# Cross-attention block followed by a top-2 mixture-of-experts feed-forward layer

A Trainium2 kernel in Tile, and a series of changes to it. Each change is traced through the code, then its result is given.

The kernel handles 4096 rows as eight groups of 512, and keeps the residual tiles `xs` and the transposed tiles `hT` in SBUF throughout. The attention phase first builds block-diagonal keys `kb`, head-masked values `vb` and an additive mask `mb`. For each group and each 128-column chunk, TensorE then forms scores for four heads at once, VectorE and ScalarE compute the softmax, and TensorE transposes the probabilities and multiplies them by `vb`; the softmax runs one step ahead of the value product. `project` adds the output projection to `xs`, normalises again and writes router `logits`. After the attention pools close, a top-2 router fills `routed`, and a loop over eight experts streams weights through `wpool` and accumulates into `xs`; waits between engines and the reuse of slots follow from the tracked accesses to each tile.

## The inputs

The reference program's inputs, by name, type and shape:

~~~text
x: float32 [2, 2048, 512]
ctx_1024: float32 [2, 77, 512]
mask_SxS2_bk1: bool [2048, 77]
L0_xattn_q_w: float32 [512, 512]
L0_xattn_q_b: float32 [512]
L0_xattn_k_w: float32 [512, 512]
L0_xattn_k_b: float32 [512]
L0_xattn_v_w: float32 [512, 512]
L0_xattn_v_b: float32 [512]
L0_xattn_o_w: float32 [512, 512]
L0_xattn_o_b: float32 [512]
L0_ffn_gate_w: float32 [8, 512]
L0_ffn_gate_up_proj: float32 [8, 512, 1024]
L0_ffn_down_proj: float32 [8, 512, 512]
~~~

## The kernel

This version passes the check below.

~~~python
import math
from contextlib import ExitStack
import concourse.bass as bass
import concourse.tile as tile
from concourse import mybir
from concourse.masks import make_identity
from concourse._compat import with_exitstack
F32 = mybir.dt.float32
U8 = mybir.dt.uint8
AF = mybir.ActivationFunctionType
ALU = mybir.AluOpType
AX = mybir.AxisListType
PSUM = bass.MemoryType.PSUM
P = 128
BATCH, SEQ, DIM = 2, 2048, 512
KEYS = 77
HEADS, HD = 16, 32
HPC = P // HD
NC = DIM // P
KW = HPC * KEYS
ROWS = [(0, 128), (128, 256), (256, KW)]
GT = 4
GROUP = GT * P
NG = BATCH * SEQ // GROUP
GPB = SEQ // GROUP
NE, FF = 8, 512
LN_EPS = 1e-5
EPS = 1e-9
MASKED, LOWEST = -3.0e38, -1.0e38
QT_BUFS, PR_BUFS, PT_BUFS = 6, 3, 4
@with_exitstack
def xattn_moe_kernel(
    ctx: ExitStack,
    tc: tile.TileContext,
    x: bass.AP,
    ctxT: bass.AP,
    mask: bass.AP,
    wqT: bass.AP,
    bq: bass.AP,
    wkT: bass.AP,
    bk: bass.AP,
    wvT: bass.AP,
    bv: bass.AP,
    woT: bass.AP,
    bo: bass.AP,
    wrT: bass.AP,
    wgu: bass.AP,
    wd: bass.AP,
    out: bass.AP,
):
    nc = tc.nc
    xg = x.rearrange("(g p t) d -> g p t d", p=P, t=GT)
    og = out.rearrange("(g p t) d -> g p t d", p=P, t=GT)
    const = ctx.enter_context(tc.tile_pool(name="const", bufs=1))
    xpool = ctx.enter_context(tc.tile_pool(name="xpool", bufs=1))
    hpool = ctx.enter_context(tc.tile_pool(name="hpool", bufs=1))
    ident = const.tile([P, P], F32, name="ident")
    make_identity(nc, ident)
    mhalf = const.tile([P, GT], F32, name="mhalf")
    nc.gpsimd.memset(mhalf, -0.5)
    order = const.tile([P, NE], F32, name="order")
    for e in range(NE):
        nc.gpsimd.memset(order[:, e : e + 1], float(NE - e))
    wr_sb = const.tile([P, NC, NE], F32, name="wr_sb")
    logits = const.tile([P, NG * GT, NE], F32, name="logits")
    routed = const.tile([P, NG * GT, NE], F32, name="routed")
    xs = [xpool.tile([P, GT, DIM], F32, name=f"x{g}") for g in range(NG)]
    hT = [hpool.tile([P, NC, GROUP], F32, name=f"h{g}") for g in range(NG // 2)]
    with ExitStack() as actx:
        ac = actx.enter_context(tc.tile_pool(name="ac", bufs=1, side="right"))
        work = actx.enter_context(tc.tile_pool(name="work", bufs=2, side="right"))
        small = actx.enter_context(tc.tile_pool(name="small", bufs=4, side="right"))
        ps_s = actx.enter_context(tc.tile_pool(name="ps_s", bufs=2, space=PSUM))
        ps_t = actx.enter_context(tc.tile_pool(name="ps_t", bufs=2, space=PSUM))
        ps_m = actx.enter_context(tc.tile_pool(name="ps_m", bufs=2, space=PSUM))
        wq_sb = ac.tile([P, NC, DIM], F32, name="wq_sb")
        bq_sb = ac.tile([P, NC], F32, name="bq_sb")
        bk_sb = ac.tile([P, NC], F32, name="bk_sb")
        bo_sb = ac.tile([P, DIM], F32, name="bo_sb")
        kb = ac.tile([P, NC, BATCH, KW], F32, name="kb")
        vb = ac.tile([P, BATCH, len(ROWS), DIM], F32, name="vb")
        mb = ac.tile([P, GPB * GT, KEYS], F32, name="mb")
        wo_sb = ac.tile([P, NC, DIM], F32, name="wo_sb")
        with tc.tile_pool(name="setup", bufs=1) as setup:
            ctx_sb = setup.tile([P, NC, BATCH * KEYS], F32, name="ctx_sb")
            wk_sb = setup.tile([P, NC, DIM], F32, name="wk_sb")
            wv_sb = setup.tile([P, NC, DIM], F32, name="wv_sb")
            bv_sb = setup.tile([P, DIM], F32, name="bv_sb")
            m8 = setup.tile([P, GPB, GT * KEYS], U8, name="m8")
            rep = setup.tile([P, NC * BATCH, HPC, KEYS], F32, name="rep")
            blk = setup.tile([P, len(ROWS), HPC], F32, name="blk")
            nc.scalar.dma_start(ctx_sb, ctxT.rearrange("(c p) k -> p c k", p=P))
            nc.scalar.dma_start(wk_sb, wkT.rearrange("(c p) o -> p c o", p=P))
            nc.sync.dma_start(xs[0], xg[0])
            nc.sync.dma_start(wq_sb, wqT.rearrange("(c p) o -> p c o", p=P))
            nc.scalar.dma_start(wv_sb, wvT.rearrange("(c p) o -> p c o", p=P))
            nc.gpsimd.dma_start(bq_sb, bq)
            nc.gpsimd.dma_start(bk_sb, bk)
            nc.gpsimd.dma_start(
                m8, mask.rearrange("(g p t) k -> p g (t k)", p=P, t=GT)
            )
            nc.gpsimd.dma_start(bv_sb, bv.partition_broadcast(P))
            nc.gpsimd.dma_start(bo_sb, bo.partition_broadcast(P))
            nc.gpsimd.dma_start(wr_sb, wrT.rearrange("(c p) e -> p c e", p=P))
            nc.sync.dma_start(xs[1], xg[1])
            nc.scalar.dma_start(wo_sb, woT.rearrange("(c p) o -> p c o", p=P))
            for g in range(2, NG):
                nc.sync.dma_start(xs[g], xg[g])
            nc.vector.tensor_scalar(
                mb.rearrange("p a k -> p (a k)"),
                m8.rearrange("p g k -> p (g k)"),
                MASKED,
                None,
                ALU.mult,
            )
            nc.gpsimd.memset(kb, 0.0)
            for c in range(NC):
                pk = ps_m.tile([P, 512], F32, tag="m", name=f"pk{c}")
                for i in range(NC):
                    nc.tensor.matmul(
                        pk[:, : BATCH * KEYS],
                        wk_sb[:, i, c * P : (c + 1) * P],
                        ctx_sb[:, i, :],
                        start=(i == 0),
                        stop=(i == NC - 1),
                    )
                for j in range(HPC):
                    rows = slice(j * HD, (j + 1) * HD)
                    nc.vector.tensor_scalar(
                        kb[rows, c, :, j * KEYS : (j + 1) * KEYS],
                        pk[rows, : BATCH * KEYS].rearrange("p (b k) -> p b k", b=BATCH),
                        bk_sb[rows, c : c + 1],
                        None,
                        ALU.add,
                    )
            nc.vector.tensor_copy(
                rep,
                ctx_sb.rearrange("p c (b k) -> p (c b) k", b=BATCH)
                .unsqueeze(2)
                .to_broadcast([P, NC * BATCH, HPC, KEYS]),
            )
            nc.gpsimd.memset(blk, 1.0)
            for r, (r0, r1) in enumerate(ROWS):
                for base, step in ((r0, -1), (KEYS - 1 - r0, 1)):
                    nc.gpsimd.affine_select(
                        out=blk[:, r, :],
                        in_=blk[:, r, :],
                        compare_op=ALU.is_ge,
                        fill=0.0,
                        base=base,
                        pattern=[[step * KEYS, HPC]],
                        channel_multiplier=-step,
                    )
            repf = rep.rearrange("p (c b) j k -> p c b (j k)", b=BATCH)
            for b in range(BATCH):
                for r, (r0, r1) in enumerate(ROWS):
                    n = r1 - r0
                    pv = ps_m.tile([P, 512], F32, tag="m", name=f"pv{b}_{r}")
                    for i in range(NC):
                        nc.tensor.matmul(
                            pv[:n, :],
                            repf[:, i, b, r0:r1],
                            wv_sb[:, i, :],
                            start=(i == 0),
                            stop=(i == NC - 1),
                        )
                    vt = work.tile([P, DIM], F32, tag="xn", name=f"vt{b}_{r}")
                    nc.vector.tensor_tensor(vt[:n], pv[:n], bv_sb[:n], ALU.add)
                    heads = (
                        blk[:n, r, :]
                        .unsqueeze(1)
                        .unsqueeze(3)
                        .to_broadcast([n, NC, HPC, HD])
                    )
                    nc.vector.tensor_tensor(
                        vb[:n, b, r, :].rearrange("p (c j d) -> p c j d", c=NC, j=HPC),
                        vt[:n].rearrange("p (c j d) -> p c j d", c=NC, j=HPC),
                        heads,
                        ALU.mult,
                    )
        hpool2 = ctx.enter_context(tc.tile_pool(name="hpool2", bufs=1))
        hT += [hpool2.tile([P, NC, GROUP], F32, name=f"h{g}") for g in range(NG // 2, NG)]
        def norm_transposed(g: int, which: str):
            mv = small.tile([P, GT, 2], F32, tag="mv", name=f"mv{which}{g}")
            for t in range(GT):
                st = small.tile([P, 6], F32, tag="st", name=f"st{which}{g}_{t}")
                nc.vector.bn_stats(st, xs[g][:, t, :])
                nc.vector.bn_aggr(mv[:, t, :], st)
            ve = small.tile([P, GT], F32, tag="ve", name=f"ve{which}{g}")
            nc.vector.tensor_scalar(ve, mv[:, :, 1], LN_EPS, None, ALU.add)
            rstd = small.tile([P, GT], F32, tag="rstd", name=f"rstd{which}{g}")
            nc.gpsimd.tensor_tensor(rstd, ve, mhalf, ALU.pow)
            for t in range(GT):
                xn = work.tile([P, DIM], F32, tag="xn", name=f"xn{which}{g}_{t}")
                nc.vector.tensor_scalar(
                    xn,
                    xs[g][:, t, :],
                    mv[:, t, 0:1],
                    rstd[:, t : t + 1],
                    ALU.subtract,
                    ALU.mult,
                )
                pt = ps_m.tile([P, 512], F32, tag="m", name=f"pt{which}{g}_{t}")
                for c in range(NC):
                    nc.tensor.transpose(
                        pt[:, c * P : (c + 1) * P], xn[:, c * P : (c + 1) * P], ident
                    )
                nc.scalar.copy(
                    hT[g][:, :, t * P : (t + 1) * P],
                    pt.rearrange("p (c k) -> p c k", c=NC),
                )
        def queries(g: int):
            norm_transposed(g, "a")
            qT = []
            for c in range(NC):
                qc = work.tile([P, GROUP], F32, tag="qT", name=f"qT{g}_{c}", bufs=QT_BUFS)
                pq = ps_m.tile([P, 512], F32, tag="m", name=f"pq{g}_{c}")
                for i in range(NC):
                    nc.tensor.matmul(
                        pq,
                        wq_sb[:, i, c * P : (c + 1) * P],
                        hT[g][:, i, :],
                        start=(i == 0),
                        stop=(i == NC - 1),
                    )
                nc.scalar.activation(
                    qc, pq, AF.Identity, bias=bq_sb[:, c : c + 1]
                )
                qT.append(qc)
            return qT
        def softmax(g: int, c: int, qT):
            b, q0 = g // GPB, (g % GPB) * GT
            halves = []
            for half in range(2):
                u = f"{g}_{c}_{half}"
                sc = ps_s.tile([P, 2, 512], F32, tag="s", name=f"sc{u}")
                for tt in range(2):
                    t = 2 * half + tt
                    nc.tensor.matmul(
                        sc[:, tt, :KW],
                        qT[c][:, t * P : (t + 1) * P],
                        kb[:, c, b, :],
                        start=True,
                        stop=True,
                    )
                pr = work.tile([P, 2, KW], F32, tag="pr", name=f"pr{u}", bufs=PR_BUFS)
                p3 = pr.rearrange("p t (j k) -> p (t j) k", k=KEYS)
                t0 = q0 + 2 * half
                nc.vector.tensor_tensor(
                    pr.rearrange("p t (j k) -> p t j k", k=KEYS),
                    sc[:, :, :KW].rearrange("p t (j k) -> p t j k", k=KEYS),
                    mb[:, t0 : t0 + 2, :].unsqueeze(2).to_broadcast([P, 2, HPC, KEYS]),
                    ALU.add,
                )
                mx = small.tile([P, 2 * HPC], F32, tag="mx", name=f"mx{u}")
                nc.vector.tensor_reduce(mx, p3, AX.X, ALU.max)
                nc.vector.tensor_scalar(mx, mx, LOWEST, None, ALU.max)
                nc.vector.tensor_tensor(
                    p3,
                    p3,
                    mx.unsqueeze(2).to_broadcast([P, 2 * HPC, KEYS]),
                    ALU.subtract,
                )
                nc.scalar.activation(pr, pr, AF.Exp, scale=1.0 / math.sqrt(HD))
                sm = small.tile([P, 2 * HPC], F32, tag="sm", name=f"sm{u}")
                nc.vector.tensor_reduce(sm, p3, AX.X, ALU.add)
                rs = small.tile([P, 2 * HPC], F32, tag="rs", name=f"rs{u}")
                nc.vector.reciprocal(rs, sm)
                nc.vector.tensor_tensor(
                    p3, p3, rs.unsqueeze(2).to_broadcast([P, 2 * HPC, KEYS]), ALU.mult
                )
                halves.append(pr)
            return halves
        def weighted_values(g: int, c: int, halves):
            b = g // GPB
            pts = []
            for r, (r0, r1) in enumerate(ROWS):
                n = r1 - r0
                pp = ps_t.tile([P, 512], F32, tag="t", name=f"pp{g}_{c}_{r}")
                for t in range(GT):
                    nc.tensor.transpose(
                        pp[:n, t * P : (t + 1) * P], halves[t // 2][:, t % 2, r0:r1], ident
                    )
                pT = work.tile([P, GROUP], F32, tag="pT", name=f"pT{g}_{c}_{r}", bufs=PT_BUFS)
                if r == 1:
                    nc.vector.tensor_copy(pT[:n], pp[:n])
                else:
                    nc.scalar.copy(pT[:n], pp[:n])
                pts.append(pT)
            pa = ps_m.tile([P, 512], F32, tag="m", name=f"pa{g}_{c}")
            for r, (r0, r1) in enumerate(ROWS):
                n = r1 - r0
                nc.tensor.matmul(
                    pa,
                    vb[:n, b, r, c * P : (c + 1) * P],
                    pts[r][:n],
                    start=(r == 0),
                    stop=(r == len(ROWS) - 1),
                )
            nc.scalar.copy(hT[g][:, c, :], pa)
        def project(g: int):
            for t in range(GT):
                po = ps_m.tile([P, 512], F32, tag="m", name=f"po{g}_{t}")
                for c in range(NC):
                    nc.tensor.matmul(
                        po,
                        hT[g][:, c, t * P : (t + 1) * P],
                        wo_sb[:, c, :],
                        start=(c == 0),
                        stop=(c == NC - 1),
                    )
                ao = work.tile([P, DIM], F32, tag="xn", name=f"ao{g}_{t}")
                nc.vector.tensor_tensor(ao, po, bo_sb, ALU.add)
                nc.vector.tensor_tensor(xs[g][:, t, :], xs[g][:, t, :], ao, ALU.add)
            norm_transposed(g, "f")
            pl = ps_m.tile([P, 512], F32, tag="m", name=f"pl{g}")
            for t in range(GT):
                for c in range(NC):
                    nc.tensor.matmul(
                        pl[:, t * NE : (t + 1) * NE],
                        hT[g][:, c, t * P : (t + 1) * P],
                        wr_sb[:, c, :],
                        start=(c == 0),
                        stop=(c == NC - 1),
                    )
            nc.vector.tensor_copy(
                logits[:, g * GT : (g + 1) * GT, :],
                pl[:, : GT * NE].rearrange("p (t e) -> p t e", e=NE),
            )
        qs = {0: queries(0)}
        steps = [(g, c) for g in range(NG) for c in range(NC)]
        halves = softmax(0, 0, qs[0])
        for n, (g, c) in enumerate(steps):
            if c == 1 and g + 1 < NG:
                qs[g + 1] = queries(g + 1)
            ahead = None
            if n + 1 < len(steps):
                ga, ca = steps[n + 1]
                ahead = softmax(ga, ca, qs[ga])
            weighted_values(g, c, halves)
            halves = ahead
            if c == NC - 1:
                project(g)
    wpool = ctx.enter_context(
        tc.tile_pool(name="wpool", bufs=2, side="right", reuse_waits="tile")
    )
    NT = NG * GT
    with tc.tile_pool(name="router", bufs=1) as rp:
        def rt(name):
            return rp.tile([P, NT, NE], F32, name=name)
        def over_experts(ap):
            return ap.unsqueeze(2).to_broadcast([P, NT, NE])
        def reduced(name, src, op):
            o = rp.tile([P, NT], F32, name=name)
            nc.vector.tensor_reduce(o, src, AX.X, op)
            return o
        ordb = order.unsqueeze(1).to_broadcast([P, NT, NE])
        lm = reduced("lm", logits, ALU.max)
        prob = rt("prob")
        nc.vector.tensor_tensor(prob, logits, over_experts(lm), ALU.subtract)
        nc.scalar.activation(prob, prob, AF.Exp)
        ls = reduced("ls", prob, ALU.add)
        lr = rp.tile([P, NT], F32, name="lr")
        nc.vector.reciprocal(lr, ls)
        nc.vector.tensor_tensor(prob, prob, over_experts(lr), ALU.mult)
        def first_max(name, src):
            m = reduced(f"{name}m", src, ALU.max)
            hit = rt(f"{name}h")
            nc.vector.tensor_tensor(hit, src, over_experts(m), ALU.is_equal)
            nc.vector.tensor_tensor(hit, hit, ordb, ALU.mult)
            f = reduced(f"{name}f", hit, ALU.max)
            nc.vector.tensor_tensor(hit, hit, over_experts(f), ALU.is_equal)
            return hit
        h1 = first_max("a", prob)
        rest = rt("rest")
        nc.vector.scalar_tensor_tensor(rest, h1, -2.0, prob, ALU.mult, ALU.add)
        h2 = first_max("b", rest)
        nc.vector.tensor_tensor(h1, h1, h2, ALU.add)
        nc.vector.tensor_tensor(routed, prob, h1, ALU.mult)
        for n in range(2):
            s = reduced(f"s{n}", routed, ALU.add)
            nc.vector.tensor_scalar(s, s, EPS, None, ALU.add)
            sr = rp.tile([P, NT], F32, name=f"sr{n}")
            nc.vector.reciprocal(sr, s)
            nc.vector.tensor_tensor(routed, routed, over_experts(sr), ALU.mult)
    fwork = ctx.enter_context(tc.tile_pool(name="fwork", bufs=2, side="right"))
    ps_g = ctx.enter_context(tc.tile_pool(name="ps_g", bufs=2, space=PSUM))
    ps_u = ctx.enter_context(tc.tile_pool(name="ps_u", bufs=2, space=PSUM))
    ps_o = ctx.enter_context(tc.tile_pool(name="ps_o", bufs=4, space=PSUM))
    NF = FF // P
    for e in range(NE):
        gu_sb = wpool.tile([P, NC, 2 * FF], F32, tag="gu", name=f"gu{e}")
        wd_sb = wpool.tile([P, NF, DIM], F32, tag="wd", name=f"wd{e}")
        nc.sync.dma_start(gu_sb, wgu[e].rearrange("(c p) q -> p c q", p=P))
        nc.sync.dma_start(wd_sb, wd[e].rearrange("(c p) d -> p c d", p=P))
        for g in range(NG):
            act = fwork.tile([P, NF, GROUP], F32, tag="act", name=f"act{e}_{g}")
            for f in range(NF):
                pg = ps_g.tile([P, 512], F32, tag="g", name=f"pg{e}_{g}_{f}")
                pu = ps_u.tile([P, 512], F32, tag="u", name=f"pu{e}_{g}_{f}")
                for dst, off in ((pg, 0), (pu, FF)):
                    for c in range(NC):
                        nc.tensor.matmul(
                            dst,
                            gu_sb[:, c, off + f * P : off + (f + 1) * P],
                            hT[g][:, c, :],
                            start=(c == 0),
                            stop=(c == NC - 1),
                        )
                sg = fwork.tile([P, GROUP], F32, tag="sg", name=f"sg{e}_{g}_{f}")
                nc.scalar.activation(sg, pg, AF.Silu)
                nc.vector.tensor_tensor(act[:, f, :], sg, pu, ALU.mult)
            for t in range(GT):
                po = ps_o.tile([P, 512], F32, tag="o", name=f"eo{e}_{g}_{t}")
                for f in range(NF):
                    nc.tensor.matmul(
                        po,
                        act[:, f, t * P : (t + 1) * P],
                        wd_sb[:, f, :],
                        start=(f == 0),
                        stop=(f == NF - 1),
                    )
                n = g * GT + t
                nc.vector.scalar_tensor_tensor(
                    xs[g][:, t, :],
                    po,
                    routed[:, n, e : e + 1],
                    xs[g][:, t, :],
                    ALU.mult,
                    ALU.add,
                )
            if e == NE - 1:
                nc.sync.dma_start(og[g], xs[g])
def kernel(
    x,
    ctx_1024,
    mask_SxS2_bk1,
    L0_xattn_q_w,
    L0_xattn_q_b,
    L0_xattn_k_w,
    L0_xattn_k_b,
    L0_xattn_v_w,
    L0_xattn_v_b,
    L0_xattn_o_w,
    L0_xattn_o_b,
    L0_ffn_gate_w,
    L0_ffn_gate_up_proj,
    L0_ffn_down_proj,
):
    import numpy as np
    import concourse.bacc as bacc
    from concourse.bass_utils import run_bass_kernel_spmd
    def c(a):
        return np.ascontiguousarray(a)
    def columns(v):
        return c(np.asarray(v).reshape(NC, P).T)
    ins = {
        "x": c(np.asarray(x).reshape(BATCH * SEQ, DIM)),
        "ctxT": c(np.asarray(ctx_1024).reshape(BATCH * KEYS, DIM).T),
        "mask": c(mask_SxS2_bk1),
        "wqT": c(np.asarray(L0_xattn_q_w).T),
        "bq": columns(L0_xattn_q_b),
        "wkT": c(np.asarray(L0_xattn_k_w).T),
        "bk": columns(L0_xattn_k_b),
        "wvT": c(np.asarray(L0_xattn_v_w).T),
        "bv": c(L0_xattn_v_b),
        "woT": c(np.asarray(L0_xattn_o_w).T),
        "bo": c(L0_xattn_o_b),
        "wrT": c(np.asarray(L0_ffn_gate_w).T),
        "wgu": c(L0_ffn_gate_up_proj),
        "wd": c(L0_ffn_down_proj),
    }
    nc = bacc.Bacc("TRN2", target_bir_lowering=False, num_devices=1)
    arrays, args = {}, []
    for name, a in ins.items():
        arrays[f"in_{name}"] = a
        dt = mybir.dt.from_np(a.dtype)
        args.append(nc.dram_tensor(f"in_{name}", a.shape, dt, kind="ExternalInput").ap())
    args.append(nc.dram_tensor("out_0", (BATCH * SEQ, DIM), F32, kind="ExternalOutput").ap())
    with tile.TileContext(nc) as tc:
        xattn_moe_kernel(tc, *args)
    r = run_bass_kernel_spmd(nc, [arrays], core_ids=[0])
    return np.asarray(r.results[0]["out_0"]).reshape(BATCH, SEQ, DIM)
~~~

## The check

Each version is built for the chip and then run in the instruction-level simulator with its race detector on. The run must end, and the outputs must be finite and agree with the reference within bounds. A version can fail by a data race (a PSUM bank conflict among them), a semaphore race, a deadlock, NaN or inf, wrong values, a read of memory that it has not written, or a refusal by the build. The simulator fills memory that was never written with NaN and refuses most reads of bytes that still belong to an earlier tile. Tile gives a tile its slot at its first write; tiles of one tag take their slots in the order in which the code first writes them, while other ready work may be reordered; a deadlock over slots is found when the kernel is built.

## Change 1, to the kernel above

~~~diff
--- before.py
+++ after.py
@@ -27,7 +27,6 @@
 LN_EPS = 1e-5
 EPS = 1e-9
 MASKED, LOWEST = -3.0e38, -1.0e38
-QT_BUFS, PR_BUFS, PT_BUFS = 6, 3, 4
 @with_exitstack
 def xattn_moe_kernel(
     ctx: ExitStack,
@@ -74,13 +73,13 @@
         ps_t = actx.enter_context(tc.tile_pool(name="ps_t", bufs=2, space=PSUM))
         ps_m = actx.enter_context(tc.tile_pool(name="ps_m", bufs=2, space=PSUM))
         wq_sb = ac.tile([P, NC, DIM], F32, name="wq_sb")
+        wo_sb = ac.tile([P, NC, DIM], F32, name="wo_sb")
         bq_sb = ac.tile([P, NC], F32, name="bq_sb")
         bk_sb = ac.tile([P, NC], F32, name="bk_sb")
         bo_sb = ac.tile([P, DIM], F32, name="bo_sb")
         kb = ac.tile([P, NC, BATCH, KW], F32, name="kb")
         vb = ac.tile([P, BATCH, len(ROWS), DIM], F32, name="vb")
         mb = ac.tile([P, GPB * GT, KEYS], F32, name="mb")
-        wo_sb = ac.tile([P, NC, DIM], F32, name="wo_sb")
         with tc.tile_pool(name="setup", bufs=1) as setup:
             ctx_sb = setup.tile([P, NC, BATCH * KEYS], F32, name="ctx_sb")
             wk_sb = setup.tile([P, NC, DIM], F32, name="wk_sb")
@@ -254,7 +253,6 @@
                 )
                 mx = small.tile([P, 2 * HPC], F32, tag="mx", name=f"mx{u}")
                 nc.vector.tensor_reduce(mx, p3, AX.X, ALU.max)
-                nc.vector.tensor_scalar(mx, mx, LOWEST, None, ALU.max)
                 nc.vector.tensor_tensor(
                     p3,
                     p3,
@@ -341,11 +339,8 @@
             halves = ahead
             if c == NC - 1:
                 project(g)
-    wpool = ctx.enter_context(
-        tc.tile_pool(name="wpool", bufs=2, side="right", reuse_waits="tile")
-    )
     NT = NG * GT
-    with tc.tile_pool(name="router", bufs=1) as rp:
+    with tc.tile_pool(name="router", bufs=1, side="right") as rp:
         def rt(name):
             return rp.tile([P, NT, NE], F32, name=name)
         def over_experts(ap):
@@ -383,6 +378,7 @@
             sr = rp.tile([P, NT], F32, name=f"sr{n}")
             nc.vector.reciprocal(sr, s)
             nc.vector.tensor_tensor(routed, routed, over_experts(sr), ALU.mult)
+    wpool = ctx.enter_context(tc.tile_pool(name="wpool", bufs=2, side="right"))
     fwork = ctx.enter_context(tc.tile_pool(name="fwork", bufs=2, side="right"))
     ps_g = ctx.enter_context(tc.tile_pool(name="ps_g", bufs=2, space=PSUM))
     ps_u = ctx.enter_context(tc.tile_pool(name="ps_u", bufs=2, space=PSUM))
@@ -431,6 +427,9 @@
                 )
             if e == NE - 1:
                 nc.sync.dma_start(og[g], xs[g])
+QT_BUFS = 6
+PR_BUFS = 3
+PT_BUFS = 4
 def kernel(
     x,
     ctx_1024,
~~~

The change drops the `LOWEST` clamp on `mx`, allocates `wo_sb` earlier, moves the buffer-count constants below `xattn_moe_kernel`, puts `router` on the right side, and opens `wpool` after it without `reuse_waits="tile"`. Two things are to be checked: whether the unclamped `mx` gives finite, correct softmax rows under `mb`, and whether first writes to `wpool` tiles wait for earlier users of those bytes.

`mb` holds the 0/1 mask times `MASKED`: -3.0e38 for a set key, -0.0 for a clear one, both finite in fp32. A score added to -3.0e38 vanishes in rounding, because fp32 spacing there is about 2e31; added to -0.0 it is unchanged. In a row with a clear key `mx` is a real score, far above `LOWEST`, so the dropped clamp selected nothing. A row without a clear key would have given `sm` 0 and NaN in the kernel at the top, which passes, so there is none. Masked entries enter `AF.Exp` near -5e37 and give 0. In every row the largest entry minus `mx` is 0 and gives 1, so `sm` is at least 1 and `rs` is finite.

`actx` closes before `router` opens, and `router` closes before `wpool` opens. The 48 KiB of `wpool` cover bytes of `ac`, `work` and `router` tiles. Each such tile's release depends on all its accessors, and the first `nc.sync.dma_start` into `gu_sb` or `wd_sb` waits for those releases. With `fwork` the right side needs 68 KiB, less than the 76 KiB held there during attention. `QT_BUFS` and its companions are looked up when the function runs, after the whole module has executed.

Verdict: it passes the check.

Result: the version passed the check.

## Change 2, on top of change 1

This one passes the check and is taken as given; some later changes start from it.

~~~diff
--- before.py
+++ after.py
@@ -456,7 +456,7 @@
     ins = {
         "x": c(np.asarray(x).reshape(BATCH * SEQ, DIM)),
         "ctxT": c(np.asarray(ctx_1024).reshape(BATCH * KEYS, DIM).T),
-        "mask": c(mask_SxS2_bk1),
+        "mask": c(mask_SxS2_bk1).view(np.uint8),
         "wqT": c(np.asarray(L0_xattn_q_w).T),
         "bq": columns(L0_xattn_q_b),
         "wkT": c(np.asarray(L0_xattn_k_w).T),
~~~

## Change 3, on top of change 2

~~~diff
--- before.py
+++ after.py
@@ -26,7 +26,6 @@
 NE, FF = 8, 512
 LN_EPS = 1e-5
 EPS = 1e-9
-MASKED, LOWEST = -3.0e38, -1.0e38
 @with_exitstack
 def xattn_moe_kernel(
     ctx: ExitStack,
@@ -87,7 +86,7 @@
             bv_sb = setup.tile([P, DIM], F32, name="bv_sb")
             m8 = setup.tile([P, GPB, GT * KEYS], U8, name="m8")
             rep = setup.tile([P, NC * BATCH, HPC, KEYS], F32, name="rep")
-            blk = setup.tile([P, len(ROWS), HPC], F32, name="blk")
+            blk = setup.tile([P, len(ROWS), P], F32, name="blk")
             nc.scalar.dma_start(ctx_sb, ctxT.rearrange("(c p) k -> p c k", p=P))
             nc.scalar.dma_start(wk_sb, wkT.rearrange("(c p) o -> p c o", p=P))
             nc.sync.dma_start(xs[0], xg[0])
@@ -108,8 +107,9 @@
             nc.vector.tensor_scalar(
                 mb.rearrange("p a k -> p (a k)"),
                 m8.rearrange("p g k -> p (g k)"),
-                MASKED,
-                None,
+                -3.0e38,
+                3.0e38,
+                ALU.mult,
                 ALU.mult,
             )
             nc.gpsimd.memset(kb, 0.0)
@@ -140,16 +140,25 @@
             )
             nc.gpsimd.memset(blk, 1.0)
             for r, (r0, r1) in enumerate(ROWS):
-                for base, step in ((r0, -1), (KEYS - 1 - r0, 1)):
-                    nc.gpsimd.affine_select(
-                        out=blk[:, r, :],
-                        in_=blk[:, r, :],
-                        compare_op=ALU.is_ge,
-                        fill=0.0,
-                        base=base,
-                        pattern=[[step * KEYS, HPC]],
-                        channel_multiplier=-step,
-                    )
+                b3 = blk[:, r, :].rearrange("p (j d) -> p j d", d=HD)
+                nc.gpsimd.affine_select(
+                    out=b3,
+                    in_=b3,
+                    compare_op=ALU.is_ge,
+                    fill=0.0,
+                    base=r0,
+                    pattern=[[-KEYS, HPC], [0, HD]],
+                    channel_multiplier=1,
+                )
+                nc.gpsimd.affine_select(
+                    out=b3,
+                    in_=b3,
+                    compare_op=ALU.is_ge,
+                    fill=0.0,
+                    base=KEYS - 1 - r0,
+                    pattern=[[KEYS, HPC], [0, HD]],
+                    channel_multiplier=-1,
+                )
             repf = rep.rearrange("p (c b) j k -> p c b (j k)", b=BATCH)
             for b in range(BATCH):
                 for r, (r0, r1) in enumerate(ROWS):
@@ -165,16 +174,10 @@
                         )
                     vt = work.tile([P, DIM], F32, tag="xn", name=f"vt{b}_{r}")
                     nc.vector.tensor_tensor(vt[:n], pv[:n], bv_sb[:n], ALU.add)
-                    heads = (
-                        blk[:n, r, :]
-                        .unsqueeze(1)
-                        .unsqueeze(3)
-                        .to_broadcast([n, NC, HPC, HD])
-                    )
                     nc.vector.tensor_tensor(
-                        vb[:n, b, r, :].rearrange("p (c j d) -> p c j d", c=NC, j=HPC),
-                        vt[:n].rearrange("p (c j d) -> p c j d", c=NC, j=HPC),
-                        heads,
+                        vb[:n, b, r, :].rearrange("p (c d) -> p c d", d=P),
+                        vt[:n].rearrange("p (c d) -> p c d", d=P),
+                        blk[:n, r, :].unsqueeze(1).to_broadcast([n, NC, P]),
                         ALU.mult,
                     )
         hpool2 = ctx.enter_context(tc.tile_pool(name="hpool2", bufs=1))
@@ -210,9 +213,8 @@
                 )
         def queries(g: int):
             norm_transposed(g, "a")
-            qT = []
+            qT = work.tile([P, NC, GROUP], F32, tag="qT", name=f"qT{g}", bufs=QT_BUFS)
             for c in range(NC):
-                qc = work.tile([P, GROUP], F32, tag="qT", name=f"qT{g}_{c}", bufs=QT_BUFS)
                 pq = ps_m.tile([P, 512], F32, tag="m", name=f"pq{g}_{c}")
                 for i in range(NC):
                     nc.tensor.matmul(
@@ -223,9 +225,8 @@
                         stop=(i == NC - 1),
                     )
                 nc.scalar.activation(
-                    qc, pq, AF.Identity, bias=bq_sb[:, c : c + 1]
-                )
-                qT.append(qc)
+                    qT[:, c, :], pq, AF.Identity, bias=bq_sb[:, c : c + 1]
+                )
             return qT
         def softmax(g: int, c: int, qT):
             b, q0 = g // GPB, (g % GPB) * GT
@@ -237,7 +238,7 @@
                     t = 2 * half + tt
                     nc.tensor.matmul(
                         sc[:, tt, :KW],
-                        qT[c][:, t * P : (t + 1) * P],
+                        qT[:, c, t * P : (t + 1) * P],
                         kb[:, c, b, :],
                         start=True,
                         stop=True,
@@ -427,7 +428,7 @@
                 )
             if e == NE - 1:
                 nc.sync.dma_start(og[g], xs[g])
-QT_BUFS = 6
+QT_BUFS = 2
 PR_BUFS = 3
 PT_BUFS = 4
 def kernel(
~~~

The change removes `MASKED` and `LOWEST`, scales the mask by two constants in turn, widens `blk` to a full head-by-column mask, and keeps each group's queries in one `qT` tile with two buffers. Two things are to be checked: whether the `work` pool with the new `qT` fits in SBUF beside `hpool2` and the other open pools, and whether subtracting `mx` from `pr` never yields NaN.

`setup` opens while `const`, `xpool`, `hpool`, `ac`, `work` and `small` are open. Per partition, before padding, these take 2,736, 65,536, 32,768, 45,536, 36,064 and 736 bytes. The `work` figure is `xn` 4,096, `qT` 2 × 8,192, `pr` 7,392 and `pT` 8,192; the new `qT` takes 16 KiB where six 2 KiB slots took 12. The sum is 183,376. The Trainium skill's page "SBUF — State Buffer" gives about 208 KiB usable, 212,992 bytes, so at most 29,616 remain. `setup` asks for 2,464 + 8,192 + 8,192 + 2,048 + 1,232 + 9,856 + 1,536 = 33,520, with `blk` grown from 48 bytes to 1,536. It does not fit. `hpool2`, at 32,768, is too large for that space as well, but it opens only after `setup` closes.

`mb` carries a second fault: -3.0e38 × 3.0e38 overflows fp32, so masked keys become -inf, and a fully masked row would subtract -inf from -inf. That needs execution. Pools are placed while the kernel is built, so the space for `setup` is missed first.

Verdict: the build refuses it.

Result: the version was refused by the build.

~~~text
ValueError: Not enough space for pool "setup" with 32.75 kb per partition, max_allocated=0 in MemoryType.SB. There was 28.5625 kb per partition left
  Pool allocated at kernel.py:82
  line 481, in kernel: xattn_moe_kernel(tc, *args)
~~~

## Change 4, on top of change 1

~~~diff
--- before.py
+++ after.py
@@ -253,6 +253,7 @@
                 )
                 mx = small.tile([P, 2 * HPC], F32, tag="mx", name=f"mx{u}")
                 nc.vector.tensor_reduce(mx, p3, AX.X, ALU.max)
+                nc.vector.tensor_scalar(mx, mx, LOWEST, None, ALU.max)
                 nc.vector.tensor_tensor(
                     p3,
                     p3,
~~~

The change adds a `tensor_scalar` that raises `mx` in place to at least `LOWEST` between the row maximum and the subtraction. Two things are to be checked: whether the in-place write of `mx` is ordered after the `tensor_reduce` and before the broadcast read, and whether every row of `pr` keeps an unmasked key so that `sm` is nonzero at the reciprocal.

`nc.vector.tensor_reduce` writes the eight columns of `mx`, the added line reads and rewrites those eight, and the `ALU.subtract` reads them through `mx.unsqueeze(2)`. All three are VectorE instructions on one tile. Its access history gives a read-after-write edge from the first to the second and from the second to the third, and waits are generated from these edges, so program order alone is not relied on. Input and output of the added line cover identical addresses, so no element overwrites another one's source.

In a row with a clear mask byte, the maximum is a real score far above -1.0e38. The clamp returns it, its entry becomes 0, `AF.Exp` gives 1 and `sm` is at least 1. A row with all 77 bytes set would reach -2.0e38, exponential 0 and `sm` 0, and 0 times an infinite reciprocal is NaN. The kernel at the top, stated to pass, has this same line between the same reduction and subtraction on the same `mask`, so the input contains no such row. The reciprocal therefore never reads zero.

Verdict: it passes the check.

Result: the version passed the check.

## Change 5, on top of change 2

~~~diff
--- before.py
+++ after.py
@@ -87,7 +87,7 @@
             bv_sb = setup.tile([P, DIM], F32, name="bv_sb")
             m8 = setup.tile([P, GPB, GT * KEYS], U8, name="m8")
             rep = setup.tile([P, NC * BATCH, HPC, KEYS], F32, name="rep")
-            blk = setup.tile([P, len(ROWS), HPC], F32, name="blk")
+            blk = setup.tile([P, len(ROWS), P], F32, name="blk")
             nc.scalar.dma_start(ctx_sb, ctxT.rearrange("(c p) k -> p c k", p=P))
             nc.scalar.dma_start(wk_sb, wkT.rearrange("(c p) o -> p c o", p=P))
             nc.sync.dma_start(xs[0], xg[0])
@@ -108,8 +108,9 @@
             nc.vector.tensor_scalar(
                 mb.rearrange("p a k -> p (a k)"),
                 m8.rearrange("p g k -> p (g k)"),
-                MASKED,
-                None,
+                -3.0e38,
+                3.0e38,
+                ALU.mult,
                 ALU.mult,
             )
             nc.gpsimd.memset(kb, 0.0)
@@ -140,16 +141,25 @@
             )
             nc.gpsimd.memset(blk, 1.0)
             for r, (r0, r1) in enumerate(ROWS):
-                for base, step in ((r0, -1), (KEYS - 1 - r0, 1)):
-                    nc.gpsimd.affine_select(
-                        out=blk[:, r, :],
-                        in_=blk[:, r, :],
-                        compare_op=ALU.is_ge,
-                        fill=0.0,
-                        base=base,
-                        pattern=[[step * KEYS, HPC]],
-                        channel_multiplier=-step,
-                    )
+                b3 = blk[:, r, :].rearrange("p (j d) -> p j d", d=HD)
+                nc.gpsimd.affine_select(
+                    out=b3,
+                    in_=b3,
+                    compare_op=ALU.is_ge,
+                    fill=0.0,
+                    base=r0,
+                    pattern=[[-KEYS, HPC], [0, HD]],
+                    channel_multiplier=1,
+                )
+                nc.gpsimd.affine_select(
+                    out=b3,
+                    in_=b3,
+                    compare_op=ALU.is_ge,
+                    fill=0.0,
+                    base=KEYS - 1 - r0,
+                    pattern=[[KEYS, HPC], [0, HD]],
+                    channel_multiplier=-1,
+                )
             repf = rep.rearrange("p (c b) j k -> p c b (j k)", b=BATCH)
             for b in range(BATCH):
                 for r, (r0, r1) in enumerate(ROWS):
@@ -165,16 +175,10 @@
                         )
                     vt = work.tile([P, DIM], F32, tag="xn", name=f"vt{b}_{r}")
                     nc.vector.tensor_tensor(vt[:n], pv[:n], bv_sb[:n], ALU.add)
-                    heads = (
-                        blk[:n, r, :]
-                        .unsqueeze(1)
-                        .unsqueeze(3)
-                        .to_broadcast([n, NC, HPC, HD])
-                    )
                     nc.vector.tensor_tensor(
-                        vb[:n, b, r, :].rearrange("p (c j d) -> p c j d", c=NC, j=HPC),
-                        vt[:n].rearrange("p (c j d) -> p c j d", c=NC, j=HPC),
-                        heads,
+                        vb[:n, b, r, :].rearrange("p (c d) -> p c d", d=P),
+                        vt[:n].rearrange("p (c d) -> p c d", d=P),
+                        blk[:n, r, :].unsqueeze(1).to_broadcast([n, NC, P]),
                         ALU.mult,
                     )
         hpool2 = ctx.enter_context(tc.tile_pool(name="hpool2", bufs=1))
@@ -210,9 +214,8 @@
                 )
         def queries(g: int):
             norm_transposed(g, "a")
-            qT = []
+            qT = work.tile([P, NC, GROUP], F32, tag="qT", name=f"qT{g}", bufs=QT_BUFS)
             for c in range(NC):
-                qc = work.tile([P, GROUP], F32, tag="qT", name=f"qT{g}_{c}", bufs=QT_BUFS)
                 pq = ps_m.tile([P, 512], F32, tag="m", name=f"pq{g}_{c}")
                 for i in range(NC):
                     nc.tensor.matmul(
@@ -223,9 +226,8 @@
                         stop=(i == NC - 1),
                     )
                 nc.scalar.activation(
-                    qc, pq, AF.Identity, bias=bq_sb[:, c : c + 1]
-                )
-                qT.append(qc)
+                    qT[:, c, :], pq, AF.Identity, bias=bq_sb[:, c : c + 1]
+                )
             return qT
         def softmax(g: int, c: int, qT):
             b, q0 = g // GPB, (g % GPB) * GT
@@ -237,7 +239,7 @@
                     t = 2 * half + tt
                     nc.tensor.matmul(
                         sc[:, tt, :KW],
-                        qT[c][:, t * P : (t + 1) * P],
+                        qT[:, c, t * P : (t + 1) * P],
                         kb[:, c, b, :],
                         start=True,
                         stop=True,
@@ -427,7 +429,7 @@
                 )
             if e == NE - 1:
                 nc.sync.dma_start(og[g], xs[g])
-QT_BUFS = 6
+QT_BUFS = 2
 PR_BUFS = 3
 PT_BUFS = 4
 def kernel(
~~~

The change multiplies the mask by -3.0e38 and then 3.0e38, expands `blk` to 128 columns per row block, and replaces the per-chunk query tiles with one `qT` tile per group at `QT_BUFS = 2`. Two things are to be checked: whether `mb` and the unclamped `mx` leave every softmax row finite, and whether the `qT` slots fit in SBUF together with all pools open at that time.

`mb` is written as `m8` × -3.0e38 × 3.0e38. For a set byte the product is -9e76, beyond the fp32 limit of about 3.4e38, so masked keys hold -inf. Rows with a clear key still get a finite `mx`, but the infinities in `mb` are a fault of their own once `softmax` reads them, which needs the kernel to execute.

One `qT` tile is now 4 × 512 × 4 = 8,192 bytes, and `QT_BUFS = 2` makes 16,384 where six 2,048-byte slots made 12,288. `work` is then 4,096 + 16,384 + 7,392 + 8,192 = 36,064 bytes per partition. With `const` 2,736, `xpool` 65,536, `hpool` 32,768, `ac` 45,536 and `small` 736 it comes to 183,376 before padding. Of the 208 KiB that the Trainium skill's page "SBUF — State Buffer" calls usable, no more than 29,616 bytes are left when `setup` opens. `setup` holds 31,984 bytes without `blk`, and `blk` at 3 × 128 × 4 adds 1,536, making 33,520. The pool cannot be placed, and this happens at build time, before any value of `mb` exists.

Verdict: the build refuses it.

Result: the version was refused by the build.

~~~text
ValueError: Not enough space for pool "setup" with 32.75 kb per partition, max_allocated=0 in MemoryType.SB. There was 28.5625 kb per partition left
  Pool allocated at kernel.py:83
  line 482, in kernel: xattn_moe_kernel(tc, *args)
~~~
